# A change to a kernel

A Trainium2 kernel in raw Bass. Each change is traced through the code before it is run; then its result is given, and at the end why.

## The inputs

The reference program's inputs, by name, type and shape:

~~~text
x: float32 [12500, 32]
src: int32 [400000]
dst: int32 [400000]
edge_attr_3: float32 [400000, 3]
edge_attr_32: float32 [400000, 32]
edge_attr_4: float32 [400000, 4]
edge_attr_5: float32 [400000, 5]
edge_attr_8: float32 [400000, 8]
edge_weight1: float32 [400000, 1]
L0_gnn_W1: float32 [32, 64]
L0_gnn_b1: float32 [64]
L0_gnn_W2: float32 [64, 256]
L0_gnn_b2: float32 [256]
L0_gnn_si_w0: float32 [8, 8]
L0_gnn_si_w1: float32 [8, 8]
L1_gnn_W: float32 [6, 8, 8]
L2_gnn_W1: float32 [32, 64]
L2_gnn_b1: float32 [64]
L2_gnn_W2: float32 [64, 32]
L2_gnn_b2: float32 [32]
L3_gnn_W1: float32 [8, 64]
L3_gnn_b1: float32 [64]
L3_gnn_W2: float32 [64, 64]
L3_gnn_b2: float32 [64]
L3_gnn_W3: float32 [64, 256]
L3_gnn_b3: float32 [256]
L3_gnn_Ws: float32 [8, 8]
L3_gnn_Wv: float32 [8, 8]
~~~

## The kernel

This version passes the check below. Parts that the changes do not touch are left out, as marked.

~~~python
from contextlib import ExitStack
import concourse.bass as bass
import numpy as np
from concourse import mybir
F32 = mybir.dt.float32
I32 = mybir.dt.int32
U32 = mybir.dt.uint32
BF16 = mybir.dt.bfloat16
ALU = mybir.AluOpType
ACT = mybir.ActivationFunctionType
AX = mybir.AxisListType.X
DVE_ONLY = [mybir.EngineType.DVE]
NODES, EDGES, FEAT, MUL = 12500, 400000, 32, 8
P = 128
TILES = 5
BLOCK = TILES * P
SLOTS = 4
REAL_BLOCKS = EDGES // BLOCK
TURNS = -(-REAL_BLOCKS // SLOTS)
BLOCKS = TURNS * SLOTS
DEEP = 5
LAG = 4
BEHIND = 1
ROUNDS = REAL_BLOCKS // DEEP
WINDOW = 64
# ... lines 26 to 39 stand in the diff
PACK = 5
PACKS = CELL_TILES // PACK
AHEAD = 2
ROUND = 12582912.0
FAR = 1000.0
ACC = NODES + DSTS
HID = 64
WPATHS = 4 * MUL * MUL
HARM = 9
OUTER = 4 * FEAT + 5 * 3 * MUL
OCH = 125
NT = 125
NODE_TILES = NODES // NT
GROUP = 10
GROUPS = NODE_TILES // GROUP
EPS = 1e-5
HALF = BLOCK // 2
V_V = 3 * MUL * MUL // 2
MSG = MUL + V_V + 3 * MUL
LO_SPLIT = REAL_BLOCKS // 125
def edge_order(a, fill=0):
    a = np.concatenate([a, np.full((BLOCKS * BLOCK - EDGES,) + a.shape[1:], fill, a.dtype)])
    a = a.reshape((BLOCKS, TILES, P) + a.shape[1:])
    a = np.moveaxis(a, 1, 2)
    return np.ascontiguousarray(np.concatenate([a, a[:SLOTS]]))
def edge_major(a):
    a = np.concatenate([a, np.zeros((BLOCKS * BLOCK - EDGES, a.shape[1]), a.dtype)])
# ... lines 67 to 123 left out
def coupling_layout(w):
# ... lines 125 to 127 left out
    for path, (le, ln, lo) in enumerate(cg):
        c = cg[le, ln, lo]
        for a in range(2 * le + 1):
            for m in range(2 * ln + 1):
                for k in range(2 * lo + 1):
                    for i in range(MUL):
                        feat = i if ln == 0 else MUL + 3 * i + m
                        row = {0: 0, 1: FEAT * (1 + a)}[le] + feat if le < 2 else \
# ... lines 136 to 143 left out
def build(nc, a, out):
    with ExitStack() as ctx:
        dram = lambda name, shape, dt: nc.dram_tensor(name, shape, dt, kind="Internal").ap()
        sb = lambda name, shape, dt=F32: ctx.enter_context(nc.sbuf_tensor(name, shape, dt))
# ... lines 148 to 151 left out
        cells = dram("cell_sources", [COVERED, BINS * CAP], BF16)
        missed_row = dram("missed", [1, P], F32)
        k = {
            "nc": nc,
            "local": sb("local", [P, BLOCKS, TILES]),
            "iota0": sb("iota0", [P, WINDOW]),
            "lo": sb("lo", [1, BLOCKS]),
            "passes": sb("passes", [1, 1], I32),
            "ident": sb("ident", [P, P]),
            "x": sb("x", [NT, NODE_TILES, FEAT]),
            "dinv": sb("dinv", [NT, NODE_TILES]),
            "eps": sb("eps", [P, 1]),
            "u": sb("u", [NT, NODE_TILES, FEAT]),
        }
        setup(nc, a, k, lo_row, span_row)
        with nc.sbuf_tensor("acc", [P, 2, ACC], F32) as k["acc"]:
            weighted_edges(nc, a, k, "weighted0", a["x"], "ef32", FEAT, ["L0_gnn_W1", "L0_gnn_W2"],
                           ["L0_gnn_b1", "L0_gnn_b2"], ACT.Relu)
            weighted_nodes(nc, a, k, "weighted0", x1, "L0_self", 0.25, 1 / np.sqrt(MUL))
            coupled_edges(nc, a, k, x1)
            coupled_nodes(nc, a, k, u1)
        with ExitStack() as conv:
            held = lambda name, shape, dt: conv.enter_context(nc.sbuf_tensor(name, shape, dt))
# ... lines 175 to 181 stand in the diff
            k["sum_parts"] = held("sum_parts", [PARTS * FEAT, FEAT], F32)
            k["acc"] = held("conv_acc", [PARTS * FEAT, 1, ACC], F32)
            cell_sweep(nc, a, k, "cells1", cells, u1)
            conv_edges(nc, a, k, "conv1", u1)
            conv1_nodes(nc, a, k, u2)
            cell_sweep(nc, a, k, "cells2", cells, u2)
            conv_edges(nc, a, k, "conv2", u2)
            conv2_nodes(nc, a, k, x3)
        with nc.sbuf_tensor("acc_last", [P, 2, ACC], F32) as k["acc"]:
            weighted_edges(nc, a, k, "weighted3", x3, "ef8", MUL, ["L3_gnn_W1", "L3_gnn_W2", "L3_gnn_W3"],
                           ["L3_gnn_b1", "L3_gnn_b2", "L3_gnn_b3"], ACT.Silu)
            weighted_nodes(nc, a, k, "weighted3", out, "L3_self", 0.25 / 4, 1 / np.sqrt(MUL))
def setup(nc, a, k, lo_row, span_row):
    with ExitStack() as ctx:
        sb = lambda name, shape, dt=F32: ctx.enter_context(nc.sbuf_tensor(name, shape, dt))
        sem = lambda name: ctx.enter_context(nc.semaphore(name))
        by_block = sb("by_block", [125, LO_SPLIT, BLOCK], I32)
        by_block_f = sb("by_block_f", [125, LO_SPLIT, BLOCK])
        by_lane = sb("by_lane", [P, BLOCKS * TILES], I32)
# ... lines 201 to 209 left out
        found, lo_stored, lo_loaded, made = sem("found"), sem("lo_stored"), sem("lo_loaded"), sem("made")
        spans_loaded, x_loaded = sem("spans_loaded"), sem("x_loaded")
        with nc.Block() as block:
            @block.sync
            def _(sp):
# ... lines 215 to 224 left out
                sp.dma_start(k["lo"][:, :], lo_row).then_inc(lo_loaded, 16)
                sp.dma_start(lo_all[:, :], lo_row.broadcast_to([P, BLOCKS])).then_inc(lo_loaded, 16)
# ... lines 227 to 229 left out
            def _(pool):
                pool.memset(k["ident"][:, :], 0.0).then_inc(made, 1)
                pool.wait_ge(made, 1)
                pool.affine_select(out=k["ident"][:, :], in_=k["ident"][:, :], compare_op=ALU.not_equal, fill=1.0,
                                   base=0, pattern=[[-1, P]], channel_multiplier=1).then_inc(made, 1)
                pool.iota(k["iota0"][:, :], pattern=[[1, WINDOW]], base=0, channel_multiplier=0,
                          allow_small_or_imprecise_dtypes=True).then_inc(made, 1)
                pool.wait_ge(made, 3)
# ... lines 238 to 251 left out
                dve.tensor_copy(k["local"][:, :, :], by_lane[:, :].rearrange("p (b t) -> p b t", t=TILES))\
# ... lines 253 to 255 left out
                dve.tensor_tensor(k["local"][:, :, :], k["local"][:, :, :],
                                  lo_all[:, :, None].broadcast_to([P, BLOCKS, TILES]), ALU.subtract)\
# ... lines 258 to 263 left out
def hold(engine, sem, value, passed):
    engine.wait_ge(sem, value)
    engine.sem_inc(passed, 1)
# ... lines 267 to 272 left out
def load_blocks(sp, k, loads, used, loaded, ended):
    def fill(slot, block):
        for dst, src in loads:
            sp.dma_start(dst[slot], src(block)).then_inc(loaded[slot], 16)
# ... lines 277 to 295 left out
class Windows:
    def __init__(self, dve, k, iota, base_f, base, stepped, parts, lead=1, blocks=BLOCKS):
# ... lines 298 to 303 left out
        dve.tensor_copy(iota[:, :], k["iota0"][:, :]).then_inc(stepped, 1)
        dve.memset(base_f[:, :], float(NODES)).then_inc(stepped, 1)
        dve.wait_ge(stepped, 3)
        dve.tensor_copy(base_f[:, lead:lead + blocks], k["lo"][:, 0:blocks]).then_inc(stepped, 1)
# ... lines 308 to 310 left out
    def next_window(self, p):
        dve = self.dve
        dve.tensor_scalar(self.iota[:, :], self.iota[:, :], float(WINDOW), None, ALU.add).then_inc(self.stepped, 1)
# ... lines 314 to 318 left out
    def bases(self, at, count=SLOTS):
        return nc_values(self.k["nc"], self.base[0:1, bass.ds(at, count)])
    def one_hot(self, dst, block, local="local"):
        return self.dve.tensor_tensor(
            dst[:, :, :], self.iota[:, None, :].broadcast_to([P, TILES, WINDOW]),
            self.k[local][:, bass.ds(block, 1), :].rearrange("p b t -> p (b t)")[:, :, None]
            .broadcast_to([P, TILES, WINDOW]), ALU.is_equal)
def nc_values(nc, row):
    return nc.values_load_multi_w_load_instructions(row, engines=DVE_ONLY, min_val=0, max_val=NODES)[1]
def weighted_edges(nc, a, k, name, table, feats, fan_in, weights, biases, func):
# ... lines 329 to 331 left out
    with ExitStack() as ctx:
        sb = lambda n, shape, dt=F32: ctx.enter_context(nc.sbuf_tensor(f"{name}_{n}", shape, dt))
        sem = lambda n: ctx.enter_context(nc.semaphore(f"{name}_{n}"))
        ring = lambda n, shape, dt=F32: [sb(f"{n}{s}", shape, dt) for s in range(SLOTS)]
        psum = lambda n, shape: ctx.enter_context(nc.psum_tensor(f"{name}_{n}_ps", shape, F32))
        idx, feat, sh = ring("idx", [P, TILES], I32), ring("feat", [fan_rows, BLOCK // halves]), ring("sh", [P, TILES, 4])
        rows, onehot, prod = ring("rows", [P, TILES, FEAT]), ring("onehot", [P, TILES, WINDOW]), ring("prod", [P, TILES, MSG])
# ... lines 339 to 352 left out
        win_ps = psum("win", [P, 512])
# ... lines 354 to 358 left out
        vec, summed, msg_ready, rows_scaled = sem("vec"), sem("summed"), sem("msg_ready"), sem("rows_scaled")
        spread, stepped = sem("spread"), sem("stepped")
        started, ended, held, zeroed = sem("started"), sem("ended"), sem("held"), sem("zeroed")
# ... lines 362 to 367 left out
        with nc.Block() as block:
            @block.sync
            def _(sp):
# ... lines 371 to 381 left out
                def fill(s, b):
                    sp.dma_start(idx[s][:, :], one(a["src_blocks"], b)).then_inc(loaded[s], 16)
                    sp.dma_start(sh[s][:, :, :].rearrange("p t c -> p (t c)"), one(a["sh4"], b, "b p t c -> p (b t c)"))\
                      .then_inc(loaded[s], 16)
# ... lines 386 to 415 left out
            def _(pe):
                def hidden_mm(b, slot, u):
# ... lines 418 to 421 left out
                    if deep and u > 0:
                        mm = pe.matmul(hid_ps[0:HID, 0:HALF], w_mid[:, u - 1, :], first[:, :], start=True, stop=True)
                    else:
                        mm = pe.matmul(hid_ps[0:halves * HID, 0:HALF], w_in[:, :], feat[slot][:, u * HALF:(u + 1) * HALF],
                                       start=True, stop=True)
                    mm.then_inc(pre_ready, 1)
                def weight_mm(b, slot, bank, tiles):
                    for t in tiles:
# ... lines 430 to 433 left out
                        mm = pe.matmul(banks[bank][:, t * WPATHS:(t + 1) * WPATHS],
# ... lines 435 to 454 left out
                with pe.Fori(0, turns.passes, 1) as p:
                    with pe.Fori(0, TURNS, 1) as i:
                        g = p * TURNS + i
                        for s in range(SLOTS):
# ... lines 459 to 462 left out
                            for t in range(TILES):
                                mm = pe.matmul(win_ps[0:MSG, 0:WINDOW],
# ... lines 465 to 563 left out
def one(src, b, to="b p t -> p (b t)"):
    return src[bass.ds(b, 1)].rearrange(to)
def coupled_edges(nc, a, k, table):
    with ExitStack() as ctx:
        sb = lambda n, shape, dt=F32: ctx.enter_context(nc.sbuf_tensor(f"coupled_{n}", shape, dt))
        sem = lambda n: ctx.enter_context(nc.semaphore(f"coupled_{n}"))
        ring = lambda n, shape, dt=F32: [sb(f"{n}{s}", shape, dt) for s in range(DEEP)]
        idx, sh = ring("idx", [P, TILES], I32), ring("sh", [P, TILES, HARM])
        rows, onehot = ring("rows", [P, TILES, FEAT]), ring("onehot", [P, TILES, WINDOW])
# ... lines 573 to 576 left out
        win_ps = [ctx.enter_context(nc.psum_tensor(f"coupled_win{b}", [P, 512], F32)) for b in range(DEEP)]
        loaded, gathered = [sem(f"loaded{s}") for s in range(DEEP)], [sem(f"gathered{s}") for s in range(DEEP)]
        msg_ready, spread, summed, stepped, ones = sem("msg_ready"), sem("spread"), sem("summed"), sem("stepped"), sem("ones")
        started, ended, harm_ready = sem("started"), sem("ended"), sem("harm_ready")
        ONES = 3 * DEEP
        with nc.Block() as block:
            @block.sync
            def _(sp):
                def fill(s, b):
                    sp.dma_start(idx[s][:, :], one(a["src_blocks"], b)).then_inc(loaded[s], 16)
                    sp.dma_start(sh[s][:, :, :].rearrange("p t c -> p (t c)"), one(a["sh9"], b, "b p t c -> p (b t c)"))\
                      .then_inc(loaded[s], 16)
# ... lines 589 to 610 left out
            def _(pe):
# ... lines 612 to 614 left out
                with pe.Fori(0, passes * ROUNDS, 1) as g:
                    for s in range(DEEP):
                        pe.wait_ge(msg_ready, g * DEEP + s + 2)
                        for c in range(2):
                            for t in range(TILES):
                                mm = pe.matmul(win_ps[s][0:OCH, c * WINDOW:(c + 1) * WINDOW],
# ... lines 621 to 634 left out
            def _(dve):
# ... lines 636 to 643 left out
                def add_window(spread_to, adds, s, at):
                    dve.wait_ge(spread, spread_to)
                    dve.wait_ge(summed, adds + 1)
                    dst = k["acc"][0:OCH, :, bass.ds(at, WINDOW)]
                    dve.tensor_tensor(dst, dst, win_ps[s][0:OCH, 0:2 * WINDOW].rearrange("p (c w) -> p c w", c=2),
                                      ALU.add).then_inc(summed, 1)
# ... lines 650 to 679 left out
def place_edges(nc, a, k, lo_row, cells, missed_row):
    with ExitStack() as ctx:
        sb = lambda n, shape, dt=F32: ctx.enter_context(nc.sbuf_tensor(f"place_{n}", shape, dt))
        sems = []
        sem = lambda n: sems.append(nc.alloc_semaphore(f"place_{n}")) or sems[-1]
        psum = lambda n, shape: ctx.enter_context(nc.psum_tensor(f"place_{n}_ps", shape, F32))
# ... lines 686 to 701 left out
        at = [sb(f"at{s}", [P, STILES, 2, CAP], BF16) for s in range(2)]
# ... lines 703 to 707 left out
        src_loaded, lo_loaded, made, step = sem("src_loaded"), sem("lo_loaded"), sem("made"), sem("step")
# ... lines 709 to 720 left out
        with nc.Block() as block:
            @block.sync
            def _(sp):
                sp.dma_start(src_i[:, :], a["src_lanes"][:, 0:ALL]).then_inc(src_loaded, 16)
                sp.dma_start(lo_all[:, :, :].rearrange("p s b -> p (s b)"),
                             lo_row[0:1, 0:BY_CELL].broadcast_to([P, BY_CELL])).then_inc(lo_loaded, 16)
# ... lines 727 to 731 left out
                sp.wait_ge(step, ONCE + COVERED * STEPS + 4)
# ... lines 733 to 735 left out
                sp.wait_ge(stored[0], 16 * (COVERED // 2) + 16)
                sp.wait_ge(stored[1], 16 * (COVERED // 2) + 16)
            @block.gpsimd
            def _(pool):
                pool.iota(k["from0"][:, :], pattern=[[1, P]], base=0, channel_multiplier=0,
                          allow_small_or_imprecise_dtypes=True).then_inc(made, 1)
                pool.iota(k["from1"][:, :], pattern=[[1, DSTS]], base=1, channel_multiplier=0,
                          allow_small_or_imprecise_dtypes=True).then_inc(made, 1)
                pool.iota(k["lane1"][:, :], pattern=[[0, 1]], base=1, channel_multiplier=1,
                          allow_small_or_imprecise_dtypes=True).then_inc(made, 1)
                pool.iota(order[:, :, :], pattern=[[-1, STILES], [1, STILES]], base=0, channel_multiplier=0,
                          allow_small_or_imprecise_dtypes=True).then_inc(made, 1)
                pool.wait_ge(made, 4)
# ... lines 749 to 764 left out
            def _(pe):
                def count(n, s):
                    pe.wait_ge(binned, n + 2)
                    for t in range(STILES):
                        mm = pe.matmul(count_ps[s][:, 0:BINS], earlier[:, :], in_bin[s][:, t, :],
                                       start=(t == 0), stop=(t == STILES - 1))
                    mm.then_inc(ranked, 1)
                def place(n, s):
                    pe.wait_ge(at_ready, n + 1)
                    pe.wait_ge(copied, n + 1)
                    for t in range(STILES):
                        mm = pe.matmul(cell_ps[s][0:BINS, 0:2 * CAP], in_bin[s][:, t, :],
                                       at[s][:, t, :, :].rearrange("p c r -> p (c r)"),
                                       start=(t == 0), stop=(t == STILES - 1))
                    mm.then_inc(placed, 1)
                def turn(n, s):
                    pe.wait_ge(copied, n + 3)
                    pe.wait_ge(dst_copied, n + 1)
                    for h in range(2):
                        mm = pe.matmul(dst_ps[h * CAP:(h + 1) * CAP, 0:CELL_TILES], cell[s][:, 1, :],
                                       same_bin[:, h::2], start=True, stop=True)
                    mm.then_inc(turned, 1)
# ... lines 787 to 801 left out
            def _(act):
# ... lines 803 to 817 left out
                with act.Fori(0, COVERED // 2 - 1, 1) as i:
# ... lines 819 to 822 left out
                copy(COVERED - 1, 1, COVERED // 2 - 1)
                copy_dst(COVERED - 2)
                copy_dst(COVERED - 1)
            @block.vector
            def _(dve):
                counted = [0]
                def then(instruction):
                    instruction.then_inc(step, 1)
                    counted[0] += 1
                    return counted[0]
                flat = lambda t: t[:, :, :].rearrange("p s t -> p (s t)")
                dve.wait_ge(src_loaded, 16)
                dve.wait_ge(made, 4)
                then(dve.tensor_scalar(earlier[:, :], k["from1"][:, 0:P], k["lane1"][:, 0:1], None, ALU.is_gt))
                then(dve.tensor_scalar(later[:, :, :], order[:, :, :], 0.0, FAR, ALU.is_ge, ALU.mult))
                dve.wait_ge(step, then(dve.tensor_copy(src_f[:, 0:ALL], src_i[:, :])))
                dve.wait_ge(step, then(dve.tensor_scalar(src_row[:, :], src_f[:, 0:ALL], 1.0 / BINS, 0.5 / BINS - 0.5,
                                                         ALU.mult, ALU.add)))
                dve.wait_ge(step, then(dve.tensor_scalar(src_row[:, :], src_row[:, :], ROUND, None, ALU.add)))
                dve.wait_ge(step, then(dve.tensor_scalar(src_row[:, :], src_row[:, :], -ROUND, None, ALU.add)))
                then(dve.scalar_tensor_tensor(flat(bin_of), src_row[:, :], -float(BINS), src_f[:, 0:ALL], ALU.mult, ALU.add))
                then(dve.tensor_scalar(flat(src1), src_row[:, :], 1.0, None, ALU.add))
# ... lines 845 to 852 stand in the diff
                dve.wait_ge(step, then(dve.tensor_tensor(
                    flat(dst_f).rearrange("p (b t) -> p b t", t=TILES), k["local"][:, 0:BY_CELL, :],
                    shift[:, :, :].rearrange("p s b -> p (s b)")[:, :, None].broadcast_to([P, BY_CELL, TILES]),
                    ALU.add)))
                then(dve.tensor_copy(flat(dst1), flat(dst_f)))
                then(dve.tensor_scalar(flat(far), flat(dst_f), float(DSTS), FAR, ALU.is_gt, ALU.mult))
                then(dve.tensor_copy(k["rest"][:, REAL_BLOCKS:, :], k["local"][:, REAL_BLOCKS:, :]))
                then(dve.tensor_scalar(widest_f[:, :], k["passes"][:, :], 0.0, None, ALU.add))
                then(dve.tensor_copy(same_bin[:, :], k["ident"][0:BINS, 0:BINS]))
                dve.wait_ge(step, counted[0])
                dve.sem_inc(set_up, 1)
                def bins(n, s):
                    dve.wait_ge(placed, n + 1)
                    dve.tensor_tensor(
                        in_bin[s][:, :, :], k["from0"][:, None, 0:BINS].broadcast_to([P, STILES, BINS]),
                        bin_of[:, bass.ds(n, 1), :].rearrange("p o t -> p (o t)")[:, :, None]
                        .broadcast_to([P, STILES, BINS]), ALU.is_equal).then_inc(binned, 1)
                def rank_and_spread(n, s, more):
                    of = lambda t: t[:, bass.ds(n, 1), :].rearrange("p o t -> p (o t)")
                    blocks = lambda t: t[:, bass.ds(n * SUPER, SUPER), :].rearrange("p b t -> p (b t)")
                    base = n * STEPS + ONCE
                    dve.wait_ge(paired, n + 2)
                    dve.tensor_scalar(twins[:, :, :], gap[s][:, :, :], 0.0, None, ALU.is_equal).then_inc(step, 1)
# ... lines 876 to 894 left out
                    dve.tensor_tensor(at_rank[:, :, :], k["from0"][:, None, 0:CAP].broadcast_to(tiles),
                                      rank[:, :, None].broadcast_to(tiles), ALU.is_equal).then_inc(step, 1)
                    dve.wait_ge(step, base + 8)
                    dve.tensor_tensor(blocks(k["rest"]), blocks(k["local"]), cov[:, :], ALU.add).then_inc(step, 1)
# ... lines 899 to 911 left out
                dve.tensor_scalar(by_row, k["local"][:, BY_CELL:REAL_BLOCKS, :], float(WINDOW), -1e6, ALU.is_lt,
                                  ALU.mult).then_inc(step, 1)
# ... lines 914 to 935 left out
def split_rows(nc, k, name, parts):
    with nc.sbuf_tensor(f"{name}_left", [NT, BINS, FEAT], F32) as left, nc.semaphore(f"{name}_split") as split:
# ... lines 938 to 949 left out
                dve.wait_ge(split, 4)
                dve.tensor_copy(part(2), left[:, :, :]).then_inc(split, 1)
                dve.wait_ge(split, 5)
def cell_sweep(nc, a, k, name, cells, table):
    with ExitStack() as ctx:
        sb = lambda n, shape, dt=F32: ctx.enter_context(nc.sbuf_tensor(f"{name}_{n}", shape, dt))
        sems = []
        sem = lambda n: sems.append(nc.alloc_semaphore(f"{name}_{n}")) or sems[-1]
        psum = lambda n, shape: ctx.enter_context(nc.psum_tensor(f"{name}_{n}_ps", shape, F32))
        wide = PARTS * FEAT
        parts = sb("parts", [NT, BINS, wide], BF16)
        split_rows(nc, k, name, parts)
# ... lines 962 to 973 stand in the diff
        idx = [sb(f"idx{s}", [P, TILES], I32) for s in range(ROW_SLOTS)]
        onehot = pair(sb, "onehot", [P, TILES, WINDOW])
        fetched = [sb(f"fetched{s}", [P, TILES, FEAT]) for s in range(ROW_SLOTS)]
        win_ps = psum("win", [P, 512])
# ... lines 978 to 984 stand in the diff
                sp.dma_start(k["sum_parts"][:, :], a["sum_parts"]).then_inc(params, 16)
                def fill(n, h):
                    sp.dma_start(src[h][:, :], cells[bass.ds(n, 1), h * HALF_BINS * CAP:(h + 1) * HALF_BINS * CAP]
# ... lines 988 to 1027 stand in the diff
                    h, b = g // HALF_PACKS, g % HALF_PACKS
                    if g % HALF_PACKS == 0:
                        pe.wait_ge(row_ready, n * 2 + h + 1)
                    pe.wait_ge(copied, n * PACKS + g + 1)
                    for c in range(PACK):
                        for q in range(2):
                            j = ((g * PACK) + c) * 2 + q
                            mm = pe.matmul(rows_ps[b][q * CAP:(q + 1) * CAP, c * wide:(c + 1) * wide],
                                           from_row[h][0:NT, j - h * HALF_BINS, :], parts[:, j, :], start=True, stop=True)
                    mm.then_inc(gathered, 1)
                def scatter(n, g):
                    h, b = g // HALF_PACKS, g % HALF_PACKS
                    if g % HALF_PACKS == 0:
                        pe.wait_ge(dst_ready, n * 2 + h + 1)
                        pe.wait_ge(summed, n * 2 + h + 1)
# ... lines 1043 to 1049 stand in the diff
                    j = i * ROW_SLOTS + q
                    pe.wait_ge(win_added, j + 1)
# ... lines 1052 to 1080 stand in the diff
                with act.Fori(0, COVERED, 1) as n:
                    for g in range(PACKS):
# ... lines 1083 to 1142 stand in the diff
        nc.all_engine_barrier()
def conv_edges(nc, a, k, name, table):
    with ExitStack() as ctx:
        sb = lambda n, shape, dt=F32: ctx.enter_context(nc.sbuf_tensor(f"{name}_{n}", shape, dt))
        sem = lambda n: ctx.enter_context(nc.semaphore(f"{name}_{n}"))
        ring = lambda n, shape, dt=F32: [sb(f"{n}{s}", shape, dt) for s in range(SLOTS)]
        idx = ring("idx", [P, TILES], I32)
        rows, onehot = ring("rows", [P, TILES, FEAT]), ring("onehot", [P, TILES, WINDOW])
        iota, base_f, base = sb("iota", [P, WINDOW]), sb("base_f", [1, BLOCKS + SLOTS]), sb("base", [1, BLOCKS + SLOTS], I32)
        win_ps = [ctx.enter_context(nc.psum_tensor(f"{name}_win{b}", [P, 512], F32)) for b in range(2)]
        loaded, gathered = [sem(f"loaded{s}") for s in range(SLOTS)], [sem(f"gathered{s}") for s in range(SLOTS)]
        msg_ready, spread, summed, stepped = sem("msg_ready"), sem("spread"), sem("summed"), sem("stepped")
        started, ended = sem("started"), sem("ended")
        with nc.Block() as block:
            @block.sync
            def _(sp):
                def fill(s, b):
                    sp.dma_start(idx[s][:, :], one(a["src_blocks"], b)).then_inc(loaded[s], 16)
                rest = Rest(sp, k)
                for s in range(SLOTS):
                    fill(s, 0 * SLOTS + s)
                with sp.Fori(0, rest.passes, 1) as p:
                    with sp.Fori(0, rest.turns, 1) as i:
                        for s in range(SLOTS):
                            sp.wait_ge(spread, (p * TURNS + i) * SLOTS + s + 1)
                            fill(s, i * SLOTS + (SLOTS + s))
# ... lines 1169 to 1183 left out
            def _(pe):
                rest = Rest(pe, k)
                with pe.Fori(0, rest.passes, 1) as p:
                    with pe.Fori(0, rest.turns, 1) as i:
                        g = p * TURNS + i
                        for s in range(SLOTS):
                            n = g * SLOTS + s
                            if s == 0:
                                pe.wait_ge(summed, n + 1)
                            else:
                                pe.wait_ge(summed, n)
                            pe.wait_ge(msg_ready, n + 1)
                            pe.wait_ge(gathered[s], g * (16 * TILES) + 16 * TILES)
                            for t in range(TILES):
                                mm = pe.matmul(win_ps[s % 2][0:FEAT, 0:WINDOW], rows[s][:, t, :], onehot[s][:, t, :],
                                               start=(t == 0), stop=(t == TILES - 1))
                            mm.then_inc(spread, 1)
            @block.vector
            def _(dve):
                win = Windows(dve, k, iota, base_f, base, stepped, None)
                dve.sem_inc(summed, 1)
                rest = Rest(dve, k)
                def add_window(n, s, at):
                    dve.wait_ge(summed, n + 1)
                    dve.wait_ge(spread, n + 1)
                    dst = k["acc"][0:FEAT, 0, bass.ds(at, WINDOW)]
                    dve.tensor_tensor(dst, dst, win_ps[s % 2][0:FEAT, 0:WINDOW], ALU.add).then_inc(summed, 1)
                with dve.Fori(0, rest.passes, 1) as p:
                    with dve.Fori(0, rest.turns, 1) as i:
                        g = p * TURNS + i
                        bases = win.bases(i * SLOTS + 1)
                        for s in range(SLOTS):
                            n = g * SLOTS + s
                            win.one_hot(onehot[s], i * SLOTS + s, "rest").then_inc(msg_ready, 1)
# ... lines 1218 to 1221 left out
def node_phase(nc, name):
    ctx = ExitStack()
    sb = lambda n, shape, dt=F32: ctx.enter_context(nc.sbuf_tensor(f"{name}_{n}", shape, dt))
    sem = lambda n: ctx.enter_context(nc.semaphore(f"{name}_{n}"))
    psum = lambda n, shape: ctx.enter_context(nc.psum_tensor(f"{name}_{n}_ps", shape, F32))
# ... lines 1227 to 1238 left out
def store_groups(sp, t, table, done, steps, stored):
    for g, _ in groups(sp):
        sp.wait_ge(done, (g + 1 + LEAD) * steps)
        sp.dma_start(table_rows(table, g), of_group(t, g)).then_inc(stored, 16)
# ... lines 1243 to 1267 left out
def pair(make, name, shape):
    return [make(f"{name}{s}", shape) for s in range(2)]
def next_group(g):
    return (g + 1) % GROUPS
def weighted_nodes(nc, a, k, name, table, self_w, agg_scale, self_scale):
    ctx, sb, sem, psum = node_phase(nc, f"{name}_nodes")
    with ctx:
# ... lines 1275 to 1282 left out
        with nc.Block() as block:
# ... lines 1284 to 1289 left out
            def _(pe):
                pe.sem_inc(mixed, LEAD)
                pe.wait_ge(scaled, 2)
                for g, s in groups(pe):
                    pe.wait_ge(copied, g * COPIES + 1)
                    for q in range(GROUP):
                        mm = pe.transpose(xt_ps[s][:, q * P:q * P + NT], x[s][:, q, :], k["ident"][0:NT, 0:NT])
                    mm.then_inc(turned, 1)
                    pe.wait_ge(copied, g * COPIES + COPIES)
                    pe.wait_ge(done, g * STEPS + 1)
                    for q in range(GROUP):
                        y = y_ps[s][:, q * FEAT:(q + 1) * FEAT]
                        pe.matmul(y, sums[s][:, q, :], ends[:, :], start=True, stop=False)
                        mm = pe.matmul(y, xt[s][:, q, :], own[:, :], start=False, stop=True)
                    mm.then_inc(mixed, 1)
# ... lines 1305 to 1332 left out
def coupled_nodes(nc, a, k, u_table):
    ctx, sb, sem, psum = node_phase(nc, "coupled_nodes")
    with ctx:
# ... lines 1336 to 1343 left out
        with nc.Block() as block:
# ... lines 1345 to 1350 left out
            def _(pe):
                pe.sem_inc(mixed, LEAD)
                pe.wait_ge(mix_ready, 1)
                for g, s in groups(pe):
                    pe.wait_ge(copied, g * COPIES + COPIES)
                    pe.wait_ge(done, g * STEPS + DEG)
                    for q in range(GROUP):
                        for c in range(2):
                            mm = pe.matmul(y_ps[s][:, q * (FEAT + 1):(q + 1) * (FEAT + 1)], sums[s][:, c, q, :],
# ... lines 1360 to 1391 left out
def conv1_nodes(nc, a, k, u_table):
    ctx, sb, sem, psum = node_phase(nc, "conv1_nodes")
    with ctx:
# ... lines 1395 to 1401 left out
        with nc.Block() as block:
# ... lines 1403 to 1409 left out
            def _(pe):
                pe.sem_inc(turned, LEAD * TURNED)
                pe.wait_ge(params, 48)
                for g, s in groups(pe):
                    pe.wait_ge(copied, g * COPIES + 1)
                    for q in range(GROUP):
                        mm = pe.matmul(agg_ps[:, q * FEAT:(q + 1) * FEAT], sums[s][:, q, :],
# ... lines 1417 to 1419 left out
                    for q in range(GROUP):
                        mm = pe.transpose(zt_ps[:, q * P:q * P + NT], z[:, q, :], k["ident"][0:NT, 0:NT])
# ... lines 1422 to 1457 left out
    ctx, sb, sem, psum = node_phase(nc, "conv2_nodes")
# ... lines 1459 to 1541 left out
~~~

## The check

Each version is built for the chip and then run in the instruction-level simulator with its race detector on. The run must end, and the outputs must be finite and agree with the reference within bounds. A version can fail by a data race, a semaphore race, a deadlock, NaN or inf, wrong values, a read of memory that it has not written, or a refusal by the build. The simulator fills memory that was never written with NaN and refuses most reads of bytes that still belong to an earlier tile. The race detector takes semaphore waits and drains, with what follows from them, as order. Queue order serves between TensorE's matmuls and transposes, except in the row-tile case below; on another engine it does not order a compute instruction's write after an earlier compute instruction's read, whatever the distance. It also counts as data races, when nothing orders them, two engines on one PSUM bank and 32-partition quadrant, reads included; two matmuls from different row tiles of one tiling mode into one bank and quadrant; and two Pool instructions in which different Q7 cores both read or both write the same 16 partitions, the cores being counted from each operand's start partition. A wait on an engine's compute instruction covers its earlier compute instructions. Most reads of SBUF or PSUM bytes last written under another tensor's name are refused, padding included.

## Change 1, to the kernel above

~~~diff
--- before.py
+++ after.py
@@ -26,14 +26,15 @@
 SUPERS = 125
 SUPER = REAL_BLOCKS // SUPERS
 STILES = SUPER * TILES
-COVERED = 90
+COVERED = 106
 BY_CELL = COVERED * SUPER
 BY_ROW = BLOCKS - BY_CELL
-ROW_SLOTS = 4
+ROW_SLOTS = 2
 CAP = 64
-DSTS = 224
+DSTS = 176
 BINS = 100
 PARTS = 3
+SAME = 4
 CELL_TILES = BINS * CAP // P
 HALF_TILES = CELL_TILES // 2
 HALF_BINS = BINS // 2
@@ -175,7 +176,7 @@
             k["cell_dst"] = held("cell_dst", [P, COVERED, CELL_TILES], BF16)
             k["rest"] = held("rest", [P, BLOCKS, TILES], F32)
             k["rest_passes"], k["rest_turns"] = held("rest_passes", [1, 1], I32), held("rest_turns", [1, 1], I32)
-            k["add_at"] = held("add_at", [1, COVERED, 3], I32)
+            k["add_at"] = held("add_at", [1, COVERED, 2], I32)
             k["from0"], k["from1"] = held("from0", [P, P], BF16), held("from1", [P, DSTS], BF16)
             k["lane1"] = held("lane1", [P, 1], F32)
             place_edges(nc, a, k, lo_row, cells, missed_row)
@@ -845,8 +846,7 @@
                 dve.wait_ge(lo_loaded, 16)
                 dve.wait_ge(step, then(dve.tensor_reduce(lo_super[:, :], lo_all[:, :, :], AX, ALU.min)))
                 then(dve.tensor_copy(k["add_at"][:, :, 0:1], lo_super[0:1, :, None]))
-                then(dve.tensor_copy(k["add_at"][:, 0:BY_ROW // 2, 1:3],
-                                     k["lo"][:, BY_CELL:].rearrange("o (n b) -> o n b", b=2)))
+                then(dve.tensor_copy(k["add_at"][:, 0:BY_ROW, 1:2], k["lo"][:, BY_CELL:, None]))
                 dve.wait_ge(step, then(dve.scalar_tensor_tensor(
                     shift[:, :, :], lo_all[:, :, :], 1.0, lo_super[:, :, None].broadcast_to([P, COVERED, SUPER]),
                     ALU.add, ALU.subtract)))
@@ -962,12 +962,12 @@
         src = pair(lambda n, shape: sb(n, shape, BF16), "src", [P, HALF_BINS * CAP])
         from_row = pair(lambda n, shape: sb(n, shape, BF16), "from_row", [P, HALF_BINS, CAP])
         to_dst = pair(lambda n, shape: sb(n, shape, BF16), "to_dst", [P, HALF_TILES, DSTS])
-        rows = [sb(f"rows{b}", [P, PACK, wide], BF16) for b in range(PACKS // 2)]
+        rows = [sb(f"rows{b}", [P, PACK, P], BF16) for b in range(PACKS // 2)]
         rows_ps = [psum(f"rows{b}", [P, 512]) for b in range(PACKS // 2)]
         sum_ps = pair(psum, "sum", [P, 512])
         src_loaded = [sem(f"src_loaded{h}") for h in range(2)]
         params, zeroed, numbered = sem("params"), sem("zeroed"), sem("numbered")
-        current = pair(sb, "current", [P, HALF_TILES])
+        current = pair(lambda n, shape: sb(n, shape, BF16), "current", [P, HALF_TILES, SAME])
         row_ready, dst_ready = sem("row_ready"), sem("dst_ready")
         gathered, copied, spread, summed = sem("gathered"), sem("copied"), sem("spread"), sem("summed")
         HALF_PACKS = PACKS // 2
@@ -978,7 +978,7 @@
         idx_loaded, started, hot = [sem(f"idx_loaded{s}") for s in range(ROW_SLOTS)], sem("started"), sem("hot")
         landed = [sem(f"landed{s}") for s in range(ROW_SLOTS)]
         win_spread, win_added = sem("win_spread"), sem("win_added")
-        PAIRS = (COVERED - 1) // 2
+        PAIRS, ROW_PAIRS = COVERED // 2, BY_ROW // 2
         with nc.Block() as block:
             @block.sync
             def _(sp):
@@ -988,40 +988,37 @@
                                  .broadcast_to([P, HALF_BINS * CAP])).then_inc(src_loaded[h], 16)
                 def number(i, q):
                     sp.dma_start(idx[q][:, :], one(a["src_blocks"], i * ROW_SLOTS + (BY_CELL + q))).then_inc(idx_loaded[q], 16)
-                def super_of(i, s, more):
+                def super_of(i, s, row, more):
                     n = i * 2 + s
-                    for h in range(2):
-                        sp.wait_ge(row_ready, n * 2 + h + 1)
-                        fill(n + 1, h)
                     if more:
-                        for b in range(2):
-                            sp.wait_ge(win_spread, n * 2 + (b + 1 + ROW_SLOTS))
-                            number(i + 1, s * 2 + b)
+                        for h in range(2):
+                            sp.wait_ge(row_ready, n * 2 + h + 1)
+                            fill(n + 1, h)
+                    if row:
+                        sp.wait_ge(win_spread, n + (1 + ROW_SLOTS))
+                        number(i + 1, s)
                 for h in range(2):
                     fill(0, h)
                 for q in range(ROW_SLOTS):
                     number(0, q)
-                with sp.Fori(0, PAIRS - 1, 1) as i:
+                with sp.Fori(0, ROW_PAIRS - 1, 1) as i:
                     for s in range(2):
-                        super_of(i, s, True)
-                super_of(PAIRS - 1, 0, True)
-                super_of(PAIRS - 1, 1, False)
-                super_of(PAIRS, 0, False)
+                        super_of(i, s, True, True)
+                with sp.Fori(ROW_PAIRS - 1, PAIRS - 1, 1) as i:
+                    for s in range(2):
+                        super_of(i, s, False, True)
+                super_of(PAIRS - 1, 0, False, True)
                 sp.wait_ge(params, 16)
             @block.gpsimd
             def _(pool):
-                def fetch(i, s):
-                    hold(pool, win_spread, i * ROW_SLOTS + s + 1, started)
-                    hold(pool, idx_loaded[s], i * 16 + 16, started)
-                    for t in range(TILES):
-                        pool.indirect_dma_start(fetched[s][:, t, :], None, table,
-                                                bass.IndirectOffsetOnAxis(ap=idx[s][:, t:t + 1].bitcast(U32), axis=0))\
-                            .then_inc(landed[s], 16)
-                with pool.Fori(0, PAIRS, 1) as i:
+                with pool.Fori(0, ROW_PAIRS, 1) as i:
                     for s in range(ROW_SLOTS):
-                        fetch(i, s)
-                for s in range(2):
-                    fetch(PAIRS, s)
+                        hold(pool, win_spread, i * ROW_SLOTS + s + 1, started)
+                        hold(pool, idx_loaded[s], i * 16 + 16, started)
+                        for t in range(TILES):
+                            pool.indirect_dma_start(fetched[s][:, t, :], None, table,
+                                                    bass.IndirectOffsetOnAxis(ap=idx[s][:, t:t + 1].bitcast(U32), axis=0))\
+                                .then_inc(landed[s], 16)
             @block.tensor
             def _(pe):
                 def gather(n, g):
@@ -1043,7 +1040,7 @@
                     pe.wait_ge(copied, n * PACKS + g + 1 + HALF_PACKS)
                     for c in range(PACK):
                         t = g * PACK + c - h * HALF_TILES
-                        mm = pe.matmul(sum_ps[h][0:wide, 0:DSTS], rows[b][:, c, :], to_dst[h][:, t, :],
+                        mm = pe.matmul(sum_ps[h][:, 0:DSTS], rows[b][:, c, :], to_dst[h][:, t, :],
                                        start=(t == 0), stop=(t == HALF_TILES - 1))
                     mm.then_inc(spread, 1)
                 def spread_rows(i, q):
@@ -1052,29 +1049,31 @@
                     pe.wait_ge(hot, j + 1)
                     pe.wait_ge(landed[q], i * (16 * TILES) + 16 * TILES)
                     for t in range(TILES):
-                        mm = pe.matmul(win_ps[0:FEAT, 0:WINDOW], fetched[q][:, t, :], onehot[q % 2][:, t, :],
+                        mm = pe.matmul(win_ps[0:FEAT, 0:WINDOW], fetched[q][:, t, :], onehot[q][:, t, :],
                                        start=(t == 0), stop=(t == TILES - 1))
                     mm.then_inc(win_spread, 1)
-                def super_of(i, s):
+                def super_of(i, s, row, more):
                     n = i * 2 + s
                     for g in range(PACKS):
-                        gather(n + (g + AHEAD) // PACKS, (g + AHEAD) % PACKS)
+                        if more or g + AHEAD < PACKS:
+                            gather(n + (g + AHEAD) // PACKS, (g + AHEAD) % PACKS)
                         scatter(n, g)
-                        if g % HALF_PACKS == 2:
-                            spread_rows(i, s * 2 + g // HALF_PACKS)
+                        if row and g == 2:
+                            spread_rows(i, s)
                 pe.sem_inc(gathered, PACKS)
                 pe.sem_inc(spread, PACKS)
                 pe.sem_inc(win_spread, ROW_SLOTS)
+                pe.wait_ge(zeroed, 1 + PACKS // 2)
                 for g in range(AHEAD):
                     gather(0, g)
-                with pe.Fori(0, PAIRS, 1) as i:
+                with pe.Fori(0, ROW_PAIRS, 1) as i:
                     for s in range(2):
-                        super_of(i, s)
-                super_of(PAIRS, 0)
-                for g in range(PACKS):
-                    if g + AHEAD < PACKS:
-                        gather(COVERED - 1, g + AHEAD)
-                    scatter(COVERED - 1, g)
+                        super_of(i, s, True, True)
+                with pe.Fori(ROW_PAIRS, PAIRS - 1, 1) as i:
+                    for s in range(2):
+                        super_of(i, s, False, True)
+                super_of(PAIRS - 1, 0, False, True)
+                super_of(PAIRS - 1, 1, False, False)
             @block.scalar
             def _(act):
                 act.sem_inc(copied, HALF_PACKS)
@@ -1083,60 +1082,68 @@
                         b = g % HALF_PACKS
                         act.wait_ge(gathered, n * PACKS + g + 1 + PACKS)
                         act.wait_ge(spread, n * PACKS + g + 1 + HALF_PACKS)
-                        nc.scalar.activation(rows[b][:, :, :].rearrange("p c f -> p (c f)"), rows_ps[b][:, 0:PACK * wide],
+                        nc.scalar.activation(rows[b][:, :, 0:wide],
+                                             rows_ps[b][:, 0:PACK * wide].rearrange("p (c f) -> p c f", c=PACK),
                                              ACT.Copy).then_inc(copied, 1)
             @block.vector
             def _(dve):
                 dve.memset(k["acc"][:, 0, :], 0.0).then_inc(zeroed, 1)
+                for b in range(PACKS // 2):
+                    dve.memset(rows[b][:, :, wide:], 0.0).then_inc(zeroed, 1)
                 dve.sem_inc(summed, 2)
-                dve.wait_ge(zeroed, 1)
+                dve.wait_ge(zeroed, 1 + PACKS // 2)
                 def half(n, h):
                     dve.wait_ge(src_loaded[h], n * 16 + 16)
                     dve.wait_ge(gathered, n * PACKS + (h + 1) * HALF_PACKS)
                     dve.tensor_scalar(from_row[h][:, :, :].rearrange("p j r -> p (j r)"), src[h][:, :], k["lane1"][:, 0:1],
                                       None, ALU.is_equal).then_inc(row_ready, 1)
-                    dve.tensor_copy(current[h][:, :], k["cell_dst"][:, bass.ds(n, 1), h * HALF_TILES:(h + 1) * HALF_TILES]
-                                    .rearrange("p o t -> p (o t)")).then_inc(numbered, 1)
+                    dve.tensor_copy(current[h][:, :, :], k["cell_dst"][:, bass.ds(n, 1), h * HALF_TILES:(h + 1) * HALF_TILES]
+                                    .rearrange("p o t -> p (o t)")[:, :, None].broadcast_to([P, HALF_TILES, SAME]))\
+                       .then_inc(numbered, 1)
                     dve.wait_ge(spread, n * PACKS + (h + 1) * HALF_PACKS)
                     dve.wait_ge(numbered, n * 2 + h + 1)
-                    for t in range(HALF_TILES):
-                        made = dve.tensor_scalar(to_dst[h][:, t, :], k["from1"][:, 0:DSTS], current[h][:, t:t + 1], None,
-                                                 ALU.is_equal)
-                    made.then_inc(dst_ready, 1)
+                    fours = [P, HALF_TILES, DSTS // SAME, SAME]
+                    dve.tensor_tensor(
+                        to_dst[h][:, :, :].rearrange("p t (g d) -> p t g d", d=SAME),
+                        k["from1"][:, None, 0:DSTS].rearrange("p o (g d) -> p o g d", d=SAME).broadcast_to(fours),
+                        current[h][:, :, None, :].broadcast_to(fours), ALU.is_equal).then_inc(dst_ready, 1)
                 def add(n, h, at):
                     dve.wait_ge(spread, n * PACKS + (h + 1) * HALF_PACKS + PACKS)
                     dve.wait_ge(summed, n * 2 + h + 2)
                     dst = k["acc"][:, 0, bass.ds(at, DSTS)]
                     dve.tensor_tensor(dst, dst, sum_ps[h][0:wide, 0:DSTS], ALU.add).then_inc(summed, 1)
-                def one_hot(n, b):
-                    rows = k["local"][:, bass.ds(n * 2 + (BY_CELL + b), 1), :].rearrange("p b t -> p (b t)")
+                def one_hot(n, q):
+                    rows = k["local"][:, bass.ds(n + BY_CELL, 1), :].rearrange("p b t -> p (b t)")
                     wide_hot = [P, TILES, WINDOW]
-                    dve.tensor_tensor(onehot[b][:, :, :], k["iota0"][:, None, :].broadcast_to(wide_hot),
+                    dve.tensor_tensor(onehot[q][:, :, :], k["iota0"][:, None, :].broadcast_to(wide_hot),
                                       rows[:, :, None].broadcast_to(wide_hot), ALU.is_equal).then_inc(hot, 1)
-                def add_rows(n, b, at):
-                    dve.wait_ge(win_spread, n * 2 + (b + 1 + ROW_SLOTS))
-                    dve.wait_ge(summed, n * 2 + (b + 3))
+                def add_rows(n, at):
+                    dve.wait_ge(win_spread, n + (1 + ROW_SLOTS))
+                    dve.wait_ge(summed, n * 2 + 3)
                     dst = k["acc"][0:FEAT, 0, bass.ds(at, WINDOW)]
                     dve.tensor_tensor(dst, dst, win_ps[0:FEAT, 0:WINDOW], ALU.add).then_inc(win_added, 1)
-                def super_of(n):
-                    one_hot(n, 0)
+                def super_of(n, q, row):
+                    if row:
+                        one_hot(n, q)
                     half(n, 1)
-                    at = nc_values(nc, k["add_at"][0:1, bass.ds(n, 1), :].rearrange("o n c -> o (n c)"))
-                    dve.wait_ge(win_added, n * 2 + 1)
+                    at = nc_values(nc, k["add_at"][0:1, bass.ds(n, 1), 0:1 + row].rearrange("o n c -> o (n c)"))
+                    dve.wait_ge(win_added, n + 1 if row else BY_ROW + 1)
                     add(n, 0, at[0])
-                    add_rows(n, 0, at[1])
-                    one_hot(n, 1)
+                    if row:
+                        add_rows(n, at[1])
                     half(n + 1, 0)
-                    dve.wait_ge(win_added, n * 2 + 2)
+                    if row:
+                        dve.wait_ge(win_added, n + 2)
                     add(n, 1, at[0])
-                    add_rows(n, 1, at[2])
                 dve.sem_inc(win_added, 1)
                 half(0, 0)
-                with dve.Fori(0, COVERED - 1, 1) as n:
-                    super_of(n)
+                with dve.Fori(0, ROW_PAIRS, 1) as i:
+                    for s in range(2):
+                        super_of(i * 2 + s, s, True)
+                with dve.Fori(BY_ROW, COVERED - 1, 1) as n:
+                    super_of(n, 0, False)
                 half(COVERED - 1, 1)
                 at = nc_values(nc, k["add_at"][0:1, COVERED - 1, 0:1])
-                dve.wait_ge(win_added, BY_ROW + 1)
                 add(COVERED - 1, 0, at[0])
                 add(COVERED - 1, 1, at[0])
         nc.clear_and_free_semaphores(sems)
~~~

### Trace

1. Hunks in order.
- Constants: COVERED 90→106, ROW_SLOTS 4→2, DSTS 224→176, new SAME=4.
- `add_at` shrinks to [1,106,2]; column 1 is filled from `k["lo"][:, BY_CELL:]`.
- `rows` widens to [P,5,128]; `current` becomes BF16 [P,25,4].
- PAIRS is redefined, and ROW_PAIRS is new.
- SP, Pool, PE and DVE loops: one row block per super, only in the first BY_ROW supers.
- The scatter writes all partitions of `sum_ps[h]`; PE waits on `zeroed`.
- ACT writes `rows[b][:, :, 0:wide]`; DVE zeroes `rows[b][:, :, wide:]`.
- `to_dst` comes from one `tensor_tensor`; the final `win_added` wait is removed.

2. Numbers. REAL_BLOCKS=625, BLOCKS=628, SUPER=5, BY_CELL=530, BY_ROW=98, PAIRS=53, ROW_PAIRS=49. CELL_TILES=50, HALF_TILES=25, PACKS=10, HALF_PACKS=5, wide=96. In the old code BY_ROW=178=2·89, which agrees with 89 supers of two blocks.

3. `add_at`. Rows 0..97 of column 1 take the 98 values of `lo[530:628]`. Rows 98..105 of column 1 stay unwritten. Are they read? The slice `0:1 + row` has width 1 when `row` is False, and the tail reads `0:1`. Only n≤97 reads width 2, so no unwritten byte is loaded.

4. SP arguments. The definition is `super_of(i, s, row, more)`. The first loop, i=0..47, passes (True, True). The second, i=48..51, passes row False, more True. The tail (52, 0) gives n=104 and fills super 105. So `fill` covers supers 0..105, and `number` covers groups 0..48, blocks 530..627, last index 48·2+530+1=627. The wait before `number(i+1, s)` is `win_spread ≥ n+3`; with the preset of 2 this means block n has been multiplied. That followed `landed[s]`, so the indirect DMAs have finished reading `idx[s]`. `fill(n+1, h)` waits `row_ready ≥ 2n+h+1`, the DVE read of `src[h]` for super n.

5. Pool. The wait `win_spread ≥ 2i+s+1` for j=2i+s means j−1 spreads are done, blocks 0..j−2. Block j−2 last read `fetched[s]`. `idx_loaded[s] ≥ 16i+16`: the next load of the slot waits on block j's spread, so only one DMA is in flight per semaphore. 49 trips match 49 loads per slot.

6. PE and DVE row path. `spread_rows` has j=2i+q=n and waits `win_added ≥ j+1`; with preset 1 that is `add_rows(j−1)` done, freeing `win_ps`. `hot ≥ j+1` is `one_hot(j)`. Is the write to `onehot[q]` ordered after PE's read for block n−2? `add_rows(n−1)` waited `win_spread ≥ n+2`, blocks 0..n−1, earlier in the DVE stream. The first two have no prior reader in this sweep.

7. Cycle check for super n. DVE: `half(n,1)` needs `gathered ≥ 10n+10`, which with preset 10 is all of super n−1's gathers, and `spread ≥ 10n+10`, all scatters of n−1. `add(n,0)` needs `spread ≥ 10n+15`, scatters g≤4 of n. PE passes `spread_rows` at g=2 on the way; it needs `hot` (issued first in `super_of`) and `add_rows(n−1)` (previous super). `gather(n,5)` is issued at g=3 and needs `row_ready ≥ 2n+2` from `half(n,1)`, already issued. `gather(n+1,0)` at g=8 needs `half(n+1,0)`, which needs `gathered` and `spread ≥ 10n+15`, met by g=4. The tail (52,1,False,False) skips gathers of super 106. No cycle appears.

8. Ordering on `acc`. `add(n,0)` waits `summed ≥ 2n+2` (preset 2: `add(n−1,1)` done) and `win_added ≥ n+1`. `add_rows(n)` waits `summed ≥ 2n+3`, so `add(n,0)`. `add(n,1)` waits `win_added ≥ n+2`, so `add_rows(n)`. For n≥98 the wait is 99 = 1+98, reachable. The removed final wait is covered, since supers 98..104 already waited for 99. n=97 waits 99 before `add(97,1)`.

9. Padding of `rows`. The memsets write columns 96..127 of each of five tiles; `zeroed` reaches 1+5=6 and PE waits for 6 before its first gather. ACT writes columns 0..95, different bytes; it also waits `gathered ≥ 11`, which follows PE's wait on `zeroed`. So all 128 columns are written under the name `rows{b}` before the first scatter reads them. The output `sum_ps[h][:, 0:176]` is 704 bytes in one bank, and `start` at t=0 clears bits on all four quadrants. Partitions 96..127 receive zeros and are not read.

10. Bank conflict on `sum_ps[h]`? Scatter at the start of a half waits `summed ≥ 2n+h+1`, that is `add(n−1,h)` done; the DVE read waits on `spread`. The added quadrant has no other user.

11. `current` and `to_dst`. The copy broadcasts BF16 `cell_dst` into [P,25,4]. Is its overwrite ordered after the previous read by the `to_dst` instruction of (n−1,h)? For h=1, `add(n−1,1)` waited `spread ≥ 10n+10`, after scatters that waited on `dst_ready` of that instruction. For `half(n+1,0)`, `add(n,0)` waited on scatters 0..4, which waited `dst_ready ≥ 2n+1`. The read follows `numbered ≥ 2n+h+1`. The patterns have three free dims: 25×44×4, with 176/4=44 exact; `from1` steps (0,4,1), `current` steps (4,0,1). Both inputs start at partition 0. Integers up to 176 are exact in BF16; larger values cannot round down to ≤176 and are marked by `far`.

12. `place_edges` with the new constants. COVERED=106 is even, as the `COVERED // 2` loops need. `iota` for `from1` has width 176, and `k["from1"][:, 0:P]` needs 128 ≤ 176. The step count ONCE is untouched: one copy replaces one copy. `by_row` reads blocks 530..624; its shape is declared in lines left out.

13. Space. The peak may lie in `place_edges`, whose tensors scale with COVERED: each [P,COVERED,25] F32 grows 16·100=1600 bytes, and `cell_dst` grows 1600. `conv_acc` is allocated after `place_edges` and shrinks by 192 bytes. The declarations in lines 686–701 are left out, so the total cannot be formed. In `cell_sweep`, `to_dst` shrinks 2·25·48·2=4800 bytes, `fetched` 1280; `rows` grows 1600, so the sweep's total falls.

14. Values. A super covers 3200 edges; at 32 edges per node on average, sorted edges would span about 100 destinations, within 176. Edges with `dst_f > DSTS` are flagged `far` and left to `k["rest"]` for `conv_edges`; that fallback lies partly in omitted lines. `acc` has NODES+176 columns, enough for `ds(at, 176)` with at ≤ 12500 and for WINDOW=64.

15. Weighing. Every semaphore count closes on first, middle and last trips, and no printed line shows a race, an unwritten read or an illegal operand. The riskiest new access is the full 128-column read of `rows[b][:, c, :]`, closed by `pe.wait_ge(zeroed, 1 + PACKS // 2)`. Remaining doubt rests on omitted lines: space in `place_edges` and the fallback for a narrower DSTS. The forecast is a pass.

Verdict before the run: it passes the check (chance of passing: 77 in 100).

### Result

The version passed the check. It also gave the right result on a Trainium2 chip.

## Why change 1 passed

A near version read memory that it had not written, or went out of bounds:

~~~text
RuntimeError: Attempt to read data for sbuf tensor add_at (id: 128) accessed memory that's potentially conflicting with
  - acc (line 168, 
~~~

From that version to this one:

~~~diff
--- before.py
+++ after.py
@@ -1127,5 +1127,5 @@
                         one_hot(n, q)
                     half(n, 1)
-                    at = nc_values(nc, k["add_at"][0:1, bass.ds(n, 1), :].rearrange("o n c -> o (n c)"))
+                    at = nc_values(nc, k["add_at"][0:1, bass.ds(n, 1), 0:1 + row].rearrange("o n c -> o (n c)"))
                     dve.wait_ge(win_added, n + 1 if row else BY_ROW + 1)
                     add(n, 0, at[0])
~~~

The weakest place was column 1 of `add_at`, now [1,106,2]. Its only printed writer is `tensor_copy(k["add_at"][:, 0:BY_ROW, 1:2], ...)`, which fills rows 0..97, since BY_ROW = 628 − 530 = 98. Rows 98..105 of that column are never written.

Before the change the copy filled rows 0..88 and the loop read all columns for exactly n = 0..88, so `:` was safe. The change adds `dve.Fori(BY_ROW, COVERED - 1, 1)`, which calls `super_of(n, 0, False)` for n = 98..104. The slice `0:1 + row` narrows the load to column 0 there, and the tail for n = 105 reads `0:1`.

The near version kept `:`, so it loaded column 1 on those trips. The deciding rule comes from the check and its message, not from a skill page: most reads of SBUF or PSUM bytes last written under another tensor's name are refused, and this load was. The message names `add_at` in conflict with `acc`, whose block had closed before `add_at` was allocated, so the unwritten bytes still belonged to it. No instruction is named; the load at n = 98 is likely the first. That value goes unused when `row` is False; its effect on a chip is not run.

The trace in hindsight. Step 3 decided it: it matched the written rows 0..97 of column 1 against the width of `0:1 + row` and the tail's `0:1`. Step 15 named the `rows` padding as riskiest; the near version's failure lay in `add_at` instead. Steps 12 to 14 rested in part on left-out lines or guesses: the shape of `by_row`, the [P,COVERED,25] F32 shapes in `place_edges`, sorted edges, and the fallback through `k["rest"]`. The pass and the chip run settle both open doubts: the space fits, and DSTS = 176 gives right values for these inputs.

To carry over. When a change fills a table column for only part of its rows (`0:BY_ROW` of COVERED) and splits or lengthens the loop that loads it, compare each trip's loaded slice with the written rows, even where the extra value is unused.
